# A change to a kernel

A Trainium2 kernel in raw Bass. Each change is traced through the code before it is run; then its result is given, and at the end why.

## The inputs

From the reference program:

~~~python
kernel_name = 'mk_vit_tower_d2_tok_img256_r4_19ad4b'
~~~

The reference program's inputs, by name, type and shape:

~~~text
x: float32 [2, 64, 64, 64]
L0_tok_conv1_w: float32 [16, 64]
L0_tok_conv1_b: float32 [16]
L0_tok_bn_gamma: float32 [16]
L0_tok_bn_beta: float32 [16]
L0_tok_bn_mean: float32 [16]
L0_tok_bn_var: float32 [16]
L0_tok_conv2_w: float32 [9, 16]
L0_tok_conv2_b: float32 [9]
L0_attn_Wq: float32 [64, 64]
L0_attn_bq: float32 [64]
L0_attn_Wk: float32 [64, 64]
L0_attn_bk: float32 [64]
L0_attn_Wv: float32 [64, 64]
L0_attn_bv: float32 [64]
L0_attn_beta: float32 [2]
L0_ffn_Wr: float32 [64, 8]
L0_ffn_W1s: float32 [64, 256]
L0_ffn_b1s: float32 [256]
L0_ffn_W2s: float32 [256, 64]
L0_ffn_b2s: float32 [64]
L0_ffn_W1p: float32 [8, 64, 256]
L0_ffn_b1p: float32 [8, 256]
L0_ffn_W2p: float32 [8, 256, 64]
L0_ffn_b2p: float32 [8, 64]
L1_attn_Wqkv: float32 [64, 192]
L1_attn_bqkv: float32 [192]
L1_ffn_ln1_w: float32 [64]
L1_ffn_ln2_w: float32 [64]
L1_ffn_wq: float32 [64, 64]
L1_ffn_wk: float32 [32, 64]
L1_ffn_wv: float32 [32, 64]
L1_ffn_wo: float32 [64, 64]
L1_ffn_router_w: float32 [8, 64]
L1_ffn_w1: float32 [8, 170, 64]
L1_ffn_w2: float32 [8, 64, 170]
L1_ffn_w3: float32 [8, 170, 64]
~~~

## The kernel

This version passes the check below. Parts that the changes do not touch are left out, as marked.

~~~python
from contextlib import ExitStack
import numpy as np
import concourse.bass as bass
from concourse import mybir
ALU = mybir.AluOpType
ACT = mybir.ActivationFunctionType
F32 = mybir.dt.float32
BF16 = mybir.dt.bfloat16
AX = mybir.AxisListType
P = 128
B = 2
C = 64
S = 64
N = C * S
NT = N // P
T = B * NT
QB = 512
NQ = N // QB
SUB = QB // P
# ... lines 20 to 24 left out
NH, NKV, HD = 4, 2, 16
ALPHA = float(np.float32(0.99))
NEG = -1e30
def stage_semaphores(nc, ctx, prefix):
    taken = []
    def zero():
        nc.clear_and_free_semaphores(taken)
        nc.all_engine_barrier()
    ctx.callback(zero)
    def sem(name):
        taken.append(nc.alloc_semaphore(prefix + name))
        return taken[-1]
    return sem
# ... lines 38 to 40 left out
    CH = B * N // QB
    with ExitStack() as ctx:
        sb = lambda n, s, d=F32: ctx.enter_context(nc.sbuf_tensor(n, s, d))
        ps = lambda n, s, d=F32: ctx.enter_context(nc.psum_tensor(n, s, d))
        sem = stage_semaphores(nc, ctx, "")
        rows = [sb(f"x_rows{i}", [P, B, NT, S + 2]) for i in range(3)]
        xc = sb("x_chan", [C, B * N])
# ... lines 48 to 58 left out
        zeroed = [sem(f"zeroed{i}") for i in range(3)]
# ... lines 60 to 66 left out
        half = CH // 2
# ... lines 68 to 95 left out
            def _(pe):
                pe.wait_ge(small_in, 64)
                for n in range(CH + 1):
                    if n < CH:
                        if n % half == 0:
                            pe.wait_ge(xc_in[n // half], 16)
                        if n >= 2:
                            pe.wait_ge(y_ready, n - 1)
                        pe.matmul(y_ps[n % 2][:, :], w1[:, :], xc[:, n * QB:(n + 1) * QB],
                                  start=True, stop=True).then_inc(y_mm, 1)
                    if n:
                        m = n - 1
                        if m >= 2:
                            pe.wait_ge(wd_ready, m - 1)
                        pe.wait_ge(y_ready, m + 1)
                        pe.matmul(wd_ps[m % 2][:, :], w2[:, :], y[:, m % 2, :],
                                  start=True, stop=True).then_inc(wd_mm, 1)
            @block.scalar
            def _(act):
                act.wait_ge(bn_ready, 1)
                act.activation(bn[:, 6:7], bn[:, 5:6], ACT.Sqrt).then_inc(bn_ready, 1)
                act.wait_ge(bn_ready, 5)
                for n in range(CH + 1):
                    if n < CH:
                        act.wait_ge(y_mm, n + 1)
                        if n >= 2:
                            act.wait_ge(wd_mm, n - 1)
                        act.activation(y[:, n % 2, :], y_ps[n % 2][:, :], ACT.Relu, bias=bn[:, 7:8],
                                       scale=bn[:, 6:7]).then_inc(y_ready, 1)
                    if n:
                        m = n - 1
                        act.wait_ge(wd_mm, m + 1)
                        act.activation(wd[:, m // half, (m % half) * QB:(m % half + 1) * QB], wd_ps[m % 2][:, :],
                                       ACT.Identity, bias=b2[:, 0:1]).then_inc(wd_ready, 1)
# ... lines 130 to 150 left out
            def _(pool):
                pool.memset(rows[2][:, :, :, :], 0.0).then_inc(zeroed[2], 1)
                taps(pool, g_step, prod_g, DVE_T, NT)
            @block.vector
            def _(dve):
                dve.memset(rows[1][:, :, :, 0:S + 2:S + 1], 0.0).then_inc(zeroed[1], 1)
                dve.memset(rows[0][:, :, :, :], 0.0).then_inc(zeroed[0], 1)
                dve.wait_ge(small_in, 64)
                dve.tensor_scalar(bn[:, 5:6], bn[:, 4:5], 1e-5, None, ALU.add).then_inc(bn_ready, 1)
                dve.wait_ge(bn_ready, 2)
                dve.reciprocal(bn[:, 5:6], bn[:, 6:7]).then_inc(bn_ready, 1)
                dve.wait_ge(bn_ready, 3)
                dve.tensor_tensor(bn[:, 6:7], bn[:, 5:6], bn[:, 1:2], ALU.mult)
                dve.tensor_tensor(bn[:, 7:8], bn[:, 0:1], bn[:, 3:4], ALU.subtract).then_inc(bn_ready, 1)
                dve.wait_ge(bn_ready, 4)
                dve.scalar_tensor_tensor(out=bn[:, 7:8], in0=bn[:, 7:8], scalar=bn[:, 6:7], in1=bn[:, 2:3],
                                         op0=ALU.mult, op1=ALU.add).then_inc(bn_ready, 1)
                taps(dve, v_step, prod_v, 0, DVE_T)
def norm_stage(nc, name, H, XT, ident, centred, eps, gain=None, U=None, paired=False, load=None):
    turns = U is None
    G = 16
    NG = T // G
    W = B * C if paired else C
    with ExitStack() as ctx:
        sb = lambda n, s, d=F32: ctx.enter_context(nc.sbuf_tensor(name + n, s, d))
        sem = stage_semaphores(nc, ctx, name)
        xc = sb("centred", [P, NG, G // 2, 2, C])
        sq = sb("squares", [P, 2, G // 2, 2, C])
        st = sb("stats", [P, 4, 2, G])
        tr_ps = [ctx.enter_context(nc.psum_tensor(f"{name}tr_ps{i}", [W, G * C // W // 4, QB], F32)) for i in range(2)]
        v_step, sq_ready, sd_ready = sem("v_step"), sem("sq_ready"), sem("sd_ready")
        xn_ready, transposed, xt_ready = sem("xn_ready"), sem("transposed"), sem("xt_ready")
        var_ready, xc_ready = sem("var_ready"), sem("xc_ready")
# ... lines 184 to 188 left out
        wide = lambda i, k: stat(i, k).unsqueeze(3).broadcast_to([P, G // 2, 2, C])
# ... lines 190 to 245 left out
            def _(pe):
                for g in range(NG if turns else 0):
                    pe.wait_ge(xn_ready, g + 1)
                    if g >= 2:
                        pe.wait_ge(xt_ready, g - 1)
                    for i in range(G * C // W):
                        if paired:
                            tile = xc[:, g, i, :, :].rearrange("p b c -> p (b c)")
                        else:
                            tile = xc[:, g, i // 2, i % 2, :]
                        mm = pe.transpose(tr_ps[g % 2][:, i // 4, (i % 4) * P:(i % 4 + 1) * P], tile, ident[:, :])
                    mm.then_inc(transposed, 1)
MAX_ROW = 32
BIAS_ROWS = MAX_ROW + 3
QUERY_PARTS, KEY_PARTS = (0, 0, 1, 0, 2, 1), (0, 1, 0, 2, 0, 1)
def attention0_steps():
    steps = [("k", c) for c in range(N // 1024)] + [("q", 0)]
# ... lines 263 to 297 left out
def attention0_stage(nc, t, H, XT, identb):
    steps = attention0_steps()
    blocks = B * NQ
    PROBS = 4
    setup = [s for s in steps if s[0] in "kqv"]
    with ExitStack() as ctx:
        sb = lambda n, s, d=F32: ctx.enter_context(nc.sbuf_tensor("at0_" + n, s, d))
        ps = lambda n, s, d=F32: ctx.enter_context(nc.psum_tensor("at0_" + n, s, d))
        sem = stage_semaphores(nc, ctx, "at0_")
# ... lines 307 to 315 left out
        bias, beta, bv = sb("bias", [P, 2]), sb("beta", [P, 1]), sb("bias_v", [P, C])
        probs = sb("probs", [P, PROBS, 2, QB])
# ... lines 318 to 322 left out
        rec, scaled = sb("rec", [P, SUB]), sb("scaled", [P, SUB, C])
        exp_ps = [ps(f"exp_ps{i}", [P, 2, QB]) for i in range(2)]
        max_ps = ps("max_ps", [P, 2, QB])
        o_ps = ps("o_ps", [P, QB])
        fin_ps = ps("fin_ps", [P, QB])
        w_in, table_in, rows_zero, nm_zero = sem("w_in"), sem("table_in"), sem("rows_zero"), sem("nm_zero")
# ... lines 329 to 335 left out
        o_copied, fin_mm, fin_read, fin_step = sem("o_copied"), sem("fin_mm"), sem("fin_read"), sem("fin_step")
        scratch = [nc.dram_tensor(f"at0_bias_part{i}", (P, P), BF16, kind="Internal").ap() for i in range(3)]
        turned = fin_ps[0:C + BIAS_ROWS, :].bitcast(BF16)
        fin = fin_ps[:, 0:SUB * (C + 1)].rearrange("p (s c) -> p s c", s=SUB)
        loads_w = 8
        half = lambda a, rows=C: slice(a * C, a * C + rows)
# ... lines 342 to 629 left out
    steps, units, slots_done, exp_done, tile_done = [], [], [], [], []
    pe = act = dve = pool = 0.0
    roped, rows_ready, closed_at = {}, {}, {}
    turned = pv = out = fin = 0
# ... lines 634 to 638 left out
    pv_end, out_end, rows, closed = {}, {}, 0, 0
# ... lines 640 to 699 left out
        at, _, kind = min((r for r in ready if r[0] <= soonest + 0.05), key=lambda r: r[1])
# ... lines 701 to 754 left out
def attention1_stage(nc, t, U, XT, ident, identb):
    steps = attention1_steps()
    blocks = len(BLOCK_ORDER)
    ROWS, M_PARTS, PROBS = 6 * HD, 3, 4
# ... lines 759 to 774 left out
    with ExitStack() as ctx:
        sb = lambda n, s, d=F32: ctx.enter_context(nc.sbuf_tensor("at1_" + n, s, d))
        ps = lambda n, s, d=F32: ctx.enter_context(nc.psum_tensor("at1_" + n, s, d))
        sem = stage_semaphores(nc, ctx, "at1_")
# ... lines 779 to 787 left out
        probs = sb("probs", [P, PROBS, 2, QB])
# ... lines 789 to 797 left out
        o_ps = ps("o_ps", [P, QB])
        w_in, filled, slot_mm, slot_done = sem("w_in"), sem("filled"), sem("slot_mm"), sem("slot_done")
# ... lines 800 to 802 left out
        pv_mm, o_copied = sem("pv_mm"), sem("o_copied")
        rec_ready, head_step, ones_in = sem("rec_ready"), sem("head_step"), sem("ones_in")
        half = lambda a: slice(a * C, (a + 1) * C)
        loads = [(w[half(0), :], t["at1_w"]), (w[half(1), :], t["at1_w"]), (cos[:, :, :], t["at1_cos"]),
                 (sin[:, :, :], t["at1_sin"]), (wo[:, :], t["at1_wo"]), (mask[:, :, :], t["causal_mask"])]
# ... lines 808 to 855 left out
        with nc.Block() as block:
            @block.sync
            def _(sp):
                for dst, src in loads:
                    sp.dma_start(dst, src).then_inc(w_in, 16)
                sp.dma_start(ones, t["at1_ones"].broadcast_to([M_PARTS, B * NKV * N])).then_inc(ones_in, 16)
                for g, (im, q) in enumerate(BLOCK_ORDER):
                    sp.wait_ge(nm_copied, g + 1)
                    for p in range(M_PARTS):
                        row = QT[ROWS + p:ROWS + p + 1, im, q, :, :].rearrange("p h (s t) -> p (h s) t", s=SUB)
                        sp.dma_start(row, nm_t[p * R:(p + 1) * R, :]).then_inc(rows_in, 16)
                sp.wait_ge(rows_in, 16 * M_PARTS * blocks)
# ... lines 868 to 950 left out
            def _(act):
                slot = units = 0
                act.wait_ge(filled, 2)
                for step, n, i in steps:
# ... lines 955 to 972 left out
                    elif step == "exp":
# ... lines 974 to 978 left out
                        act.activation(probs[:, units % PROBS, :, c0:QB], exp_ps[slot % 2][:, :, c0:QB], ACT.Exp,
                                       scale=HD ** -0.5).then_inc(slot_done, 1)
# ... lines 981 to 1064 left out
GATE_PARTS, BIAS_PARTS = (0, 0, 0, 1, 1, 2), (0, 1, 2, 0, 1, 0)
# ... lines 1066 to 1069 left out
    steps = [("logits", 0, 0)]
# ... lines 1071 to 1092 left out
class ExpertWeights:
    def __init__(self, nc, ctx, name, t, size, shared, gated):
        sb = lambda n, s, d=F32: ctx.enter_context(nc.sbuf_tensor(name + n, s, d))
        sem = stage_semaphores(nc, ctx, name + "load_")
# ... lines 1097 to 1102 left out
        self.tensors = wr, w1, w2, pick, rank, b1, b2
        self.router_in, self.w_in = sem("router_in"), sem("w_in")
        half = lambda a: slice(a * C, a * C + C)
# ... lines 1106 to 1111 left out
        self.loads = len(self.rest)
    def load(self, sp):
        for dst, src in self.router:
            sp.dma_start(dst, src).then_inc(self.router_in, 16)
        for dst, src in self.rest:
            sp.dma_start(dst, src).then_inc(self.w_in, 16)
def moe_stage(nc, name, H, XT, ident, identb, weights, size, shared, gated, denom_eps, residual=None, out=None):
    E = NE + shared
    NB = N // QB
# ... lines 1121 to 1124 left out
    parts = (0, 1, 2) if gated else GATE_PARTS
    GR = len(parts) * E
    GK = C
    steps = moe_steps(PER, shared)
    gates_to = lambda n: n // PER * (PER - shared) + max(n % PER - shared + 1, 0)
    with ExitStack() as ctx:
        sb = lambda n, s, d=F32: ctx.enter_context(nc.sbuf_tensor(name + n, s, d))
        ps = lambda n, s, d=F32: ctx.enter_context(nc.psum_tensor(name + n, s, d))
        sem = stage_semaphores(nc, ctx, name)
# ... lines 1134 to 1142 left out
        col = sb("cols", [P, 4, T])
        act_out = sb("act_out", [P, 2, B, QB]) if gated else None
        hid = sb("hidden", [P, HB, TPU, B, QB])
        o_sb = sb("o_sb", [P, QB])
        up = [ps(f"up{i}", [P, B, QB]) for i in range(2)]
        gate_ps = ps("gate_ps", [P, B, QB])
        o_ps = ps("o_ps", [P, QB])
        fin_ps = ps("fin_ps", [P, QB])
        router_in, w_in = weights.router_in, weights.w_in
# ... lines 1152 to 1155 left out
        cols_ready, turned, gate_in = sem("cols_ready"), sem("turned"), sem("gate_in")
# ... lines 1157 to 1159 left out
        o_copied, fin_mm, fin_read, mixed = sem("o_copied"), sem("fin_mm"), sem("fin_read"), sem("mixed")
        out_written = sem("out_written")
        half = lambda a, rows=C: slice(a * C, a * C + rows)
        fin = fin_ps[:, :].rearrange("p (s b c) -> p s b c", s=SUB, b=B)
        turned_ps = fin_ps[:, :].bitcast(BF16)
        by_tile = lambda x: x.rearrange("p (b t) c -> p t b c", b=B)
        first_ps, later_ps = (gate_ps[:, 0, :], gate_ps[:, 1, :]), (o_ps, fin_ps)
        late = [SUB + i * (NT - SUB) // LATE_LOGITS for i in range(LATE_LOGITS + 1)]
        def gating(eng, stepped, blocks):
# ... lines 1169 to 1176 left out
            def wide(a):
                return a.unsqueeze(2).broadcast_to([P, a.shape[1], NE])
# ... lines 1179 to 1182 left out
            for nb in blocks:
# ... lines 1184 to 1231 left out
                first = 0
# ... lines 1233 to 1238 left out
        with nc.Block() as block:
            @block.sync
            def _(sp):
                if not gated:
                    sp.wait_ge(b2_step, 5)
                    for a in range(2):
                        for i, part in enumerate(BIAS_PARTS):
                            sp.dma_start(b2_rows[a * C + i * E:a * C + (i + 1) * E, :],
                                         b2_part[part][:, :]).then_inc(b2_in, 16)
                if out is not None:
                    image = lambda x, b, nb: x[:, (b * NT + nb * SUB) * C:(b * NT + (nb + 1) * SUB) * C]
                    for nb in range(NB):
                        sp.wait_ge(mixed, 2 * (nb + 1))
                        for b in range(B):
                            sp.dma_start(image(out, b, nb), image(H[:, :, :].rearrange("p t f -> p (t f)"), b, nb)
                                         ).then_inc(out_written, 16)
                    sp.wait_ge(out_written, 16 * B * NB)
                sp.wait_ge(weights.router_in, 16 * 3)
            @block.tensor
            def _(pe):
                fins = turns = 0
                for step, n, i in steps:
                    nb, k = divmod(n, PER)
                    cols = slice(nb * QB, (nb + 1) * QB)
# ... lines 1263 to 1335 left out
            def _(act):
# ... lines 1337 to 1339 left out
                for step, n, i in steps:
                    k = n % PER
                    if step == "logits" and n in (0, LATE_LOGITS):
                        src, t0, t1 = (later_ps, SUB, NT) if n else (first_ps, 0, SUB)
                        act.wait_ge(logits_mm, n + 1)
                        for b in range(B):
                            act.activation(logits[:, B * t0:B * t1, :].rearrange("p (t b) e -> p b t e", b=B)[:, b],
                                           src[b][:, t0 * NE:t1 * NE].rearrange("p (t e) -> p t e", e=NE),
                                           ACT.Copy).then_inc(logits_in, 1)
                        if n == 0:
                            exponentials(slice(0, B * SUB), first_centred)
                            act.wait_ge(w_in, 16 * weights.loads)
                    elif step == "gate" and n == shared + 1:
                        exponentials(slice(B * SUB, T), rest_centred)
                    elif step == "up" and not gated:
# ... lines 1355 to 1357 left out
                        act.activation(hid[:, n % HB, i, :, :], up[i][:, :, :], ACT.Gelu,
                                       bias=b1[:, 2 * k + i:2 * k + i + 1]).then_inc(hid_ready, 1)
# ... lines 1360 to 1364 left out
                    elif step == "turn":
                        act.wait_ge(turned, n + 1)
                        act.activation(gate_t[:, n * QB:(n + 1) * QB], turned_ps[:, 0:QB], ACT.Copy).then_inc(gate_in, 1)
                    elif step == "out":
                        act.wait_ge(down_mm, (n + 1) * PER)
                        if n:
                            act.wait_ge(fin_mm, n)
                        act.activation(o_sb[:, :], o_ps[:, :], ACT.Copy).then_inc(o_copied, 1)
            @block.gpsimd
            def _(pool):
                pool.memset(gate_cols[:, :, :], 0.0).then_inc(cols_zero, 1)
                pool.memset(gate[:, :, :], 1.0).then_inc(cols_zero, 1)
                if residual is not None:
                    for nb in range(NB):
                        blk = slice(nb * SUB, (nb + 1) * SUB)
                        pool.wait_ge(mixed, 2 * nb + 1)
                        pool.tensor_tensor(by_tile(H[:, :, :])[:, blk], by_tile(H[:, :, :])[:, blk],
                                           by_tile(residual[:, :, :])[:, blk], ALU.add).then_inc(mixed, 1)
            @block.vector
            def _(dve):
                if not gated:
                    dve.wait_ge(w_in, 16 * weights.loads)
# ... lines 1387 to 1396 left out
                for step, n, i in steps:
# ... lines 1398 to 1403 left out
                    elif step == "up" and i == 1 and gated:
# ... lines 1405 to 1408 left out
                        dve.tensor_tensor(hid[:, n % HB, 0, :, :], act_out[:, n % 2, :, :], up[1][:, :, :],
                                          ALU.mult).then_inc(hid_ready, 1)
                    elif step == "gate":
# ... lines 1412 to 1415 left out
                        dve.tensor_tensor(tile, tile, gate_ps[:, :, :].unsqueeze(1).broadcast_to([P, TPU, B, QB]),
                                          ALU.mult).then_inc(weighted, 1)
# ... lines 1418 to 1421 left out
                    elif step == "fin":
                        blk = slice(n * SUB, (n + 1) * SUB)
                        dve.wait_ge(fin_mm, n + 1)
                        if residual is not None and n:
                            dve.wait_ge(mixed, 2 * n)
                        h = by_tile(H[:, :, :])[:, blk]
                        dve.tensor_tensor(h, h, fin, ALU.add).then_inc(fin_read, 1)
                        if residual is not None:
# ... lines 1430 to 1571 stand in the diff
        H = sb("H", [P, T, C])
        ident = sb("ident", [P, P])
        identb = sb("identb", [P, P], BF16)
        gains = sb("gains", [2 * C, 2])
        ident_in, gains_in, ident_cast = (
            ctx.enter_context(nc.semaphore(n)) for n in ("ident_in", "gains_in", "ident_cast"))
        with nc.Block() as block:
            @block.sync
            def _(sp):
                sp.dma_start(ident[:, :], t["ident"]).then_inc(ident_in, 16)
                for a in range(2):
                    sp.dma_start(gains[a * C:(a + 1) * C, :], t["gains"]).then_inc(gains_in, 16)
                sp.wait_ge(gains_in, 32)
            @block.vector
            def _(dve):
                dve.wait_ge(ident_in, 16)
                dve.tensor_copy(identb[:, :], ident[:, :]).then_inc(ident_cast, 1)
                dve.wait_ge(ident_cast, 1)
        involution_stage(nc, t, H)
        with ExitStack() as c2:
            XT = c2.enter_context(nc.sbuf_tensor("XT", [B * C, N], F32))
            norm_stage(nc, "ln1_", H, XT, ident, True, 1e-5, paired=True)
            attention0_stage(nc, t, H, XT, identb)
        with ExitStack() as c2:
            XT = c2.enter_context(nc.sbuf_tensor("XT2", [B * C, N], F32))
# ... lines 1597 to 1614 stand in the diff
            weights = ExpertWeights(nc, c2, "moe1_", t, F1, 0, True)
            norm_stage(nc, "rms2_", U, XT, ident, False, 1e-6, gain=gains[:, 1:2], paired=True, load=weights.load)
            moe_stage(nc, "moe1_", U, XT, ident, identb, weights, F1, 0, True, 1e-9, residual=H, out=out)
def bias_table():
    n = np.arange(N, dtype=np.float64)
    return np.stack([f(2 * np.pi * n / period) for period in (24.0, 720.0) for f in (np.cos, np.sin)]
                    ).astype(np.float32)
def key_bias_rows():
    table = bias_table()
    low_type = mybir.dt.np(BF16)
    parts, rest = [], table
    for _ in range(3):
        parts.append(rest.astype(low_type))
        rest = rest - parts[-1].astype(np.float32)
    rows = np.zeros((2, BIAS_ROWS, N), low_type)
    rows[:, 0:4 * len(KEY_PARTS)] = np.concatenate([parts[k] for k in KEY_PARTS])
    rows[0, MAX_ROW:MAX_ROW + 3] = 1
    tiles = rows.reshape(2, BIAS_ROWS, NT // 2, 2, P)
    out = np.zeros((2, C + BIAS_ROWS, NT // 2, P), low_type)
    out[:, 0:BIAS_ROWS], out[:, C:] = tiles[:, :, :, 0], tiles[:, :, :, 1]
# ... lines 1635 to 1645 stand in the diff
    return {"at1_cos": np.cos(angle), "at1_sin": np.sin(angle)}
def causal_masks():
    n = np.arange(P)
    after = (n[None, :] > n[:, None]) * np.float32(NEG)
    return np.stack([after, after.T], 1).astype(mybir.dt.np(BF16))
def output_rows(wo):
    a = np.zeros((NH, 32, NH, C + 1), np.float32)
# ... lines 1653 to 1671 left out
def layouts(i):
    f = lambda n: np.asarray(i[n])
    x = f("x")
    a = {
# ... lines 1676 to 1687 left out
        "at0_table": bias_table().reshape(P, -1),
        **key_bias_rows(),
        "rank": np.arange(NE, 0, -1, dtype=np.float32)[None],
        "moe0_router": f("L0_ffn_Wr"),
        "moe0_w1": joined_units(np.concatenate([f("L0_ffn_W1s")[None], f("L0_ffn_W1p")]).transpose(1, 0, 2)
                                ).reshape(C, -1, 2, P),
        "moe0_w2": unit_rows(np.concatenate([f("L0_ffn_W2s")[None], f("L0_ffn_W2p")])),
# ... lines 1695 to 1703 stand in the diff
        "at1_wo": output_rows(f("L1_ffn_wo")),
        **rotary_tables(),
        "causal_mask": causal_masks(),
        "at1_ones": np.ones((1, B * NKV * N), mybir.dt.np(BF16)),
        "moe1_router": f("L1_ffn_router_w").T,
        "moe1_w1": np.stack([joined_units(f(n).transpose(2, 0, 1)) for n in ("L1_ffn_w1", "L1_ffn_w3")], 2),
# ... lines 1710 to 1727 left out
~~~

## The check

Each version is built for the chip and then run in the instruction-level simulator with its race detector on. The run must end, and the outputs must be finite and agree with the reference within bounds. A version can fail by a data race, a semaphore race, a deadlock, NaN or inf, wrong values, a read of memory that it has not written, or a refusal by the build. The simulator fills memory that was never written with NaN and refuses most reads of bytes that still belong to an earlier tile.

## Change 1, to the kernel above

~~~diff
--- before.py
+++ after.py
@@ -1430,142 +1430,274 @@
                             dve.wait_ge(fin_read, n + 1)
                             dve.sem_inc(mixed, 1)
                 dve.wait_ge(fin_read, NB)
-def linear_attention_stage(nc, t, H, XT):
-    NBL = 2 * NQ
+class LinearWeights:
+    def __init__(self, nc, ctx, t):
+        sb = lambda n, s, d=F32: ctx.enter_context(nc.sbuf_tensor("lin_" + n, s, d))
+        sem = stage_semaphores(nc, ctx, "lin_load_")
+        wq, wk, wkv = sb("wq", [P, P]), sb("wk", [P, P]), sb("wkv", [P, 4 * C])
+        b_qk, b_kv = sb("b_qk", [P, 2]), sb("b_kv", [P, 4 * C])
+        decay, q_decay, k_decay = sb("decay", [P, 3 * P]), sb("q_decay", [P, 2 * P]), sb("k_decay", [P, 2])
+        self.tensors = wq, wk, wkv, b_qk, b_kv, decay, q_decay, k_decay
+        self.w_in = sem("w_in")
+        self.loads = [(wq[:, :], t["lin_wq"]), (wk[:, :], t["lin_wk"]), (wkv[:, :], t["lin_wkv"]), (b_qk[:, :], t["lin_b_qk"]),
+                      (b_kv[:, :], t["lin_b_kv"].broadcast_to([P, 4 * C])), (decay[:, :], t["lin_decay"]),
+                      (q_decay[:, :], t["lin_q_decay"].broadcast_to([P, 2 * P])), (k_decay[:, :], t["lin_k_decay"])]
+    def load(self, sp):
+        for dst, src in self.loads:
+            sp.dma_start(dst, src).then_inc(self.w_in, 16)
+def linear_attention_stage(nc, H, U, XT, ident, gain, weights):
+    L = 2 * P
+    CH = N // L
+    NB = CH // 2
+    BUFS = 3
+    ADD, CENTRE, FIRST, SCALE, SECOND, LAST, TURN = 3, 4, 5, 6, 7, 8, 9
+    steps = 2 * (NB - 1) + TURN + 1
     with ExitStack() as ctx:
         sb = lambda n, s, d=F32: ctx.enter_context(nc.sbuf_tensor("lin_" + n, s, d))
         ps = lambda n, s, d=F32: ctx.enter_context(nc.psum_tensor("lin_" + n, s, d))
         sem = stage_semaphores(nc, ctx, "lin_")
-        w = sb("w", [C, 3 * C])
-        b_qk = sb("b_qk", [P, 1])
-        b_kv = sb("b_kv", [P, 2 * C])
-        decay = sb("decay", [P, P])
-        q_decay = sb("q_decay", [C, P])
-        k_decay = sb("k_decay", [P, 1])
-        BUFS = 3
-        q_t, k_t, qd_t = (sb(n, [C, BUFS, QB]) for n in ("q_t", "k_t", "qd_t"))
-        kv = sb("kv", [P, BUFS, SUB, 2 * C])
-        kd = sb("kd", [P, 2, SUB, C])
-        pr = sb("probs", [P, 2, SUB, P])
-        state = sb("state", [C, B, NT + 1, C])
-        qk_ps, kv_ps = ps("qk_ps", [P, 2, QB]), ps("kv_ps", [P, 2, SUB, 2 * C])
-        sc_ps, st_ps, out_ps = ps("sc_ps", [P, SUB, P]), ps("st_ps", [C, SUB, C]), ps("out_ps", [P, SUB, C])
-        w_in, proj, q_ready, k_ready, kv_ready, kd_ready, qd_ready = (
-            sem(n) for n in ("w_in", "proj", "q_ready", "k_ready", "kv_ready", "kd_ready", "qd_ready"))
-        scored, pr_ready, st_mm, st_ready, out_mm, out_read, zeroed = (
-            sem(n) for n in ("scored", "pr_ready", "st_mm", "st_ready", "out_mm", "out_read", "zeroed"))
-        loads = [(w[:, :], t["lin_w"]), (b_qk[:, :], t["lin_b_qk"]), (b_kv[:, :], t["lin_b_kv"].broadcast_to([P, 2 * C])),
-                 (decay[:, :], t["lin_decay"]), (q_decay[:, :], t["lin_q_decay"].broadcast_to([C, P])),
-                 (k_decay[:, :], t["lin_k_decay"])]
-        first = lambda n: (n % B) * N + (n // B) * QB
+        wq, wk, wkv, b_qk, b_kv, decay, q_decay, k_decay = weights.tensors
+        b_q = sb("b_q", [P, 1])
+        q_t, k_t, qd_t = (sb(n, [P, BUFS, L]) for n in ("q_t", "k_t", "qd_t"))
+        kv = sb("kv", [P, BUFS, 2, 2, B, C])
+        kd = sb("kd", [P, 2, 2, B, C])
+        pr = sb("probs", [P, 2, B, 3 * P])
+        state = sb("state", [P, BUFS, P])
+        o_sb = sb("o_sb", [P, 2, L])
+        xc, xn = sb("centred", [P, 2, SUB, B, C]), sb("scaled", [P, 2, SUB, B, C])
+        sq = sb("squares", [P, 2, SUB, B, C])
+        st = sb("stats", [P, 2, 6, SUB, B])
+        qk_ps, kv_ps = ps("qk_ps", [P, 2, L]), ps("kv_ps", [P, 2, 2, B, C])
+        sc_ps, st_ps = ps("sc_ps", [P, B, QB]), ps("st_ps", [P, QB])
+        o_ps, fin_ps, tr_ps = ps("o_ps", [P, QB]), ps("fin_ps", [P, QB]), ps("tr_ps", [P, QB])
+        qk_mm, kv_mm, q_ready, k_ready, kv_ready = sem("qk_mm"), sem("kv_mm"), sem("q_ready"), sem("k_ready"), sem("kv_ready")
+        kd_ready, qd_ready, scored, pr_ready = sem("kd_ready"), sem("qd_ready"), sem("scored"), sem("pr_ready")
+        st_mm, st_ready, zeroed, b_ready = sem("st_mm"), sem("st_ready"), sem("zeroed"), sem("b_ready")
+        out_mm, o_copied, fin_mm, added = sem("out_mm"), sem("o_copied"), sem("fin_mm"), sem("added")
+        summed, mean_ready, xc_ready, sq_ready = sem("summed"), sem("mean_ready"), sem("xc_ready"), sem("sq_ready")
+        var_ready, sd_ready, rec_ready, u_ready = sem("var_ready"), sem("sd_ready"), sem("rec_ready"), sem("u_ready")
+        sq2_ready, ms_ready, rms_ready, rec2_ready = sem("sq2_ready"), sem("ms_ready"), sem("rms_ready"), sem("rec2_ready")
+        xn_ready, turned, xt_ready, var_sum, ms_sum = sem("xn_ready"), sem("turned"), sem("xt_ready"), sem("var_sum"), sem("ms_sum")
+        half = lambda a: slice(a * C, (a + 1) * C)
+        cols = lambda kt: slice(0, L) if kt == 0 else slice(L, L + P)
+        by_tile = lambda x: x[:, :, :].rearrange("p (b t) c -> p t b c", b=B)
+        wide = lambda j, i: st[:, j % 2, i, :, :].unsqueeze(3).broadcast_to([P, SUB, B, C])
+        def block_at(n, stage):
+            j, odd = divmod(n - stage, 2)
+            return j if not odd and 0 <= j < NB else None
         with nc.Block() as block:
             @block.sync
             def _(sp):
-                for dst, src in loads:
-                    sp.dma_start(dst, src).then_inc(w_in, 16)
+                sp.wait_ge(weights.w_in, 16 * len(weights.loads))
             @block.tensor
             def _(pe):
-                pe.wait_ge(w_in, 16 * len(loads))
-                for n in range(NBL + 2):
-                    if n < NBL:
-                        if n >= 2:
-                            pe.wait_ge(q_ready, n - 1)
-                            pe.wait_ge(k_ready, n - 1)
-                            pe.wait_ge(kv_ready, n - 1)
-                        x = XT[:, first(n):first(n) + QB]
-                        pe.matmul(qk_ps[:, n % 2, :], w[:, 0:2 * C], x, start=True, stop=True)
-                        for i in range(SUB):
-                            mm = pe.matmul(kv_ps[:, n % 2, i, :], x[:, i * P:(i + 1) * P], w[:, C:3 * C],
-                                           start=True, stop=True)
-                        mm.then_inc(proj, 1)
-                    if 1 <= n <= NBL:
-                        m = n - 1
+                pe.wait_ge(weights.w_in, 16 * len(weights.loads))
+                for n in range(steps):
+                    if n < CH:
+                        x = XT[:, n * L:(n + 1) * L]
+                        if n:
+                            pe.wait_ge(q_ready, n)
+                            pe.wait_ge(k_ready, n)
+                        pe.matmul(qk_ps[:, 0, :], wq[:, :], x, start=True, stop=True)
+                        pe.matmul(qk_ps[:, 1, :], wk[:, :], x, start=True, stop=True).then_inc(qk_mm, 1)
+                        if n:
+                            pe.wait_ge(kv_ready, n)
+                        for i in range(2):
+                            mm = pe.matmul(kv_ps[:, i, :, :, :].rearrange("p k b c -> p (k b c)"), x[:, i * P:(i + 1) * P],
+                                           wkv[:, :], start=True, stop=True)
+                        mm.then_inc(kv_mm, 1)
+                    m = n - 1
+                    if 0 <= m < CH:
                         pe.wait_ge(q_ready, m + 1)
                         pe.wait_ge(k_ready, m + 1)
                         if m:
                             pe.wait_ge(pr_ready, m)
-                            pe.wait_ge(st_ready, m)
-                        for i in range(SUB):
-                            mm = pe.matmul(sc_ps[:, i, :], k_t[:, m % BUFS, i * P:(i + 1) * P],
-                                           q_t[:, m % BUFS, i * P:(i + 1) * P], start=True, stop=True)
+                        for kt in range(2):
+                            for a in range(B):
+                                mm = pe.matmul(sc_ps[:, a, cols(kt)], k_t[half(a), m % BUFS, kt * P:(kt + 1) * P],
+                                               q_t[half(a), m % BUFS, kt * P:L], start=True, stop=True)
                         mm.then_inc(scored, 1)
                         pe.wait_ge(kd_ready, m + 1)
-                        for i in range(SUB):
-                            mm = pe.matmul(st_ps[:, i, :], kd[:, m % 2, i, :], kv[:, m % BUFS, i, C:2 * C],
-                                           start=True, stop=True)
+                        pe.wait_ge(kv_ready, m + 1)
+                        if m:
+                            pe.wait_ge(st_ready, m)
+                        for i in range(2):
+                            mm = pe.matmul(st_ps[:, 0:P], kd[:, m % 2, i, :, :].rearrange("p b c -> p (b c)"),
+                                           kv[:, m % BUFS, i, 1, :, :].rearrange("p b c -> p (b c)"), start=(i == 0),
+                                           stop=(i == 1))
                         mm.then_inc(st_mm, 1)
-                    if n >= 2:
-                        m = n - 2
+                    m = n - 2
+                    if 0 <= m < CH:
                         pe.wait_ge(pr_ready, m + 1)
-                        pe.wait_ge(st_ready, m + 1)
                         pe.wait_ge(qd_ready, m + 1)
                         if m:
-                            pe.wait_ge(out_read, m)
+                            pe.wait_ge(st_ready, m)
+                            pe.wait_ge(o_copied, m)
+                            pe.matmul(o_ps[:, 0:L], state[:, m % BUFS, :], qd_t[:, m % BUFS, :], start=True, stop=False)
+                        for kt in range(2):
+                            for a in range(B):
+                                mm = pe.matmul(o_ps[half(a), kt * P:L], kv[:, m % BUFS, kt, 1, a, :], pr[:, m % 2, a, cols(kt)],
+                                               start=(m == 0 and kt == 0), stop=(kt == 1))
+                        mm.then_inc(out_mm, 1)
+                    m = n - ADD
+                    if 0 <= m < CH:
+                        pe.wait_ge(o_copied, m + 1)
+                        if m:
+                            pe.wait_ge(added, m)
+                        for i in range(2):
+                            mm = pe.transpose(fin_ps[:, i * P:(i + 1) * P], o_sb[:, m % 2, i * P:(i + 1) * P], ident[:, :])
+                        mm.then_inc(fin_mm, 1)
+                    j = block_at(n, TURN)
+                    if j is not None:
+                        pe.wait_ge(xn_ready, j + 1)
+                        if j:
+                            pe.wait_ge(xt_ready, j)
                         for i in range(SUB):
-                            pe.matmul(out_ps[:, i, :], pr[:, m % 2, i, :], kv[:, m % BUFS, i, C:2 * C],
-                                      start=True, stop=False)
-                            mm = pe.matmul(out_ps[:, i, :], qd_t[:, m % BUFS, i * P:(i + 1) * P],
-                                           state[:, m % B, (m // B) * SUB + i, :], start=False, stop=True)
-                        mm.then_inc(out_mm, 1)
+                            mm = pe.transpose(tr_ps[:, i * P:(i + 1) * P], xn[:, j % 2, i, :, :].rearrange("p b c -> p (b c)"),
+                                              ident[:, :])
+                        mm.then_inc(turned, 1)
             @block.scalar
             def _(act):
-                act.wait_ge(w_in, 16 * len(loads))
-                for n in range(NBL):
-                    act.wait_ge(proj, n + 1)
-                    if n >= BUFS:
-                        act.wait_ge(scored, n - BUFS + 1)
-                    act.wait_ge(q_ready, n + 1)
-                    act.activation(k_t[:, n % BUFS, :], qk_ps[C:2 * C, n % 2, :], ACT.Identity,
-                                   bias=b_qk[C:2 * C, :]).then_inc(k_ready, 1)
-                    act.wait_ge(kv_ready, n + 1)
-                    if n >= 2:
-                        act.wait_ge(st_mm, n - 1)
-                    act.activation(kd[:, n % 2, :, :], kv[:, n % BUFS, :, 0:C], ACT.Copy,
-                                   scale=k_decay[:, 0:1]).then_inc(kd_ready, 1)
+                act.wait_ge(weights.w_in, 16 * len(weights.loads))
+                act.activation(b_q[:, :], b_qk[:, 0:1], ACT.Copy, scale=C ** -0.5).then_inc(b_ready, 1)
+                act.wait_ge(b_ready, 1)
+                for n in range(steps):
+                    if n < CH:
+                        act.wait_ge(qk_mm, n + 1)
+                        if n >= BUFS:
+                            act.wait_ge(scored, n - BUFS + 1)
+                            act.wait_ge(qd_ready, n - BUFS + 1)
+                        act.activation(q_t[:, n % BUFS, :], qk_ps[:, 0, :], ACT.Identity, bias=b_q[:, :],
+                                       scale=C ** -0.5).then_inc(q_ready, 1)
+                        act.activation(k_t[:, n % BUFS, :], qk_ps[:, 1, :], ACT.Identity, bias=b_qk[:, 1:2]).then_inc(k_ready, 1)
+                    j = block_at(n, FIRST)
+                    if j is not None:
+                        act.wait_ge(xc_ready, j + 1)
+                        if j:
+                            act.wait_ge(var_sum, j)
+                        act.activation(sq[:, 0, :, :, :], xc[:, j % 2, :, :, :], ACT.Square).then_inc(sq_ready, 1)
+                        act.wait_ge(var_ready, j + 1)
+                        act.activation(st[:, j % 2, 2, :, :], st[:, j % 2, 1, :, :], ACT.Sqrt).then_inc(sd_ready, 1)
+                    j = block_at(n, SECOND)
+                    if j is not None:
+                        act.wait_ge(u_ready, j + 1)
+                        if j:
+                            act.wait_ge(ms_sum, j)
+                        act.activation(sq[:, 1, :, :, :], by_tile(U)[:, j * SUB:(j + 1) * SUB], ACT.Square).then_inc(sq2_ready, 1)
+                        act.wait_ge(ms_ready, j + 1)
+                        act.activation(st[:, j % 2, 4, :, :], st[:, j % 2, 3, :, :], ACT.Sqrt).then_inc(rms_ready, 1)
+                    m = n - 2
+                    if 0 <= m < CH:
+                        act.wait_ge(out_mm, m + 1)
+                        if m >= 2:
+                            act.wait_ge(fin_mm, m - 1)
+                        act.activation(o_sb[:, m % 2, :], o_ps[:, 0:L], ACT.Copy).then_inc(o_copied, 1)
+                    j = block_at(n, TURN)
+                    if j is not None:
+                        act.wait_ge(turned, j + 1)
+                        act.activation(XT[:, j * QB:(j + 1) * QB], tr_ps[:, :], ACT.Copy, scale=gain).then_inc(xt_ready, 1)
+            @block.gpsimd
+            def _(pool):
+                pool.wait_ge(weights.w_in, 16 * len(weights.loads))
+                for n in range(steps):
+                    if n < CH:
+                        pool.wait_ge(q_ready, n + 1)
+                        if n >= BUFS:
+                            pool.wait_ge(out_mm, n - BUFS + 1)
+                        pool.tensor_tensor(qd_t[:, n % BUFS, :], q_t[:, n % BUFS, :], q_decay[:, :], ALU.mult).then_inc(qd_ready, 1)
+                        pool.wait_ge(kv_ready, n + 1)
+                        if n >= 2:
+                            pool.wait_ge(st_mm, n - 1)
+                        pool.tensor_tensor(kd[:, n % 2, :, :, :].rearrange("p i b c -> p i (b c)"),
+                                           kv[:, n % BUFS, :, 0, :, :].rearrange("p i b c -> p i (b c)"),
+                                           k_decay[:, :].unsqueeze(2).broadcast_to([P, 2, B * C]), ALU.mult).then_inc(kd_ready, 1)
+                    j = block_at(n, CENTRE)
+                    if j is not None:
+                        rows = slice(j * SUB, (j + 1) * SUB)
+                        pool.wait_ge(mean_ready, j + 1)
+                        if j >= 2:
+                            pool.wait_ge(u_ready, j - 1)
+                        pool.tensor_tensor(xc[:, j % 2, :, :, :], by_tile(H)[:, rows], wide(j, 0), ALU.add).then_inc(xc_ready, 1)
+                    j = block_at(n, SCALE)
+                    if j is not None:
+                        rows = slice(j * SUB, (j + 1) * SUB)
+                        pool.wait_ge(rec_ready, j + 1)
+                        pool.wait_ge(xc_ready, j + 1)
+                        pool.tensor_tensor(by_tile(U)[:, rows], xc[:, j % 2, :, :, :], wide(j, 2), ALU.mult).then_inc(u_ready, 1)
+                    j = block_at(n, LAST)
+                    if j is not None:
+                        rows = slice(j * SUB, (j + 1) * SUB)
+                        pool.wait_ge(rec2_ready, j + 1)
+                        pool.wait_ge(u_ready, j + 1)
+                        if j >= 2:
+                            pool.wait_ge(turned, j - 1)
+                        pool.tensor_tensor(xn[:, j % 2, :, :, :], by_tile(U)[:, rows], wide(j, 4), ALU.mult).then_inc(xn_ready, 1)
             @block.vector
             def _(dve):
-                dve.memset(state[:, :, 0, :], 0.0).then_inc(zeroed, 1)
+                dve.memset(state[:, :, :], 0.0).then_inc(zeroed, 1)
                 dve.wait_ge(zeroed, 1)
-                dve.wait_ge(w_in, 16 * len(loads))
-                for n in range(NBL + 2):
-                    if n < NBL:
-                        dve.wait_ge(proj, n + 1)
+                dve.wait_ge(weights.w_in, 16 * len(weights.loads))
+                for n in range(steps):
+                    if n < CH:
+                        dve.wait_ge(kv_mm, n + 1)
                         if n >= BUFS:
                             dve.wait_ge(out_mm, n - BUFS + 1)
-                        dve.tensor_scalar(q_t[:, n % BUFS, :], qk_ps[0:C, n % 2, :], b_qk[0:C, :], C ** -0.5, ALU.add,
-                                          ALU.mult).then_inc(q_ready, 1)
-                        dve.tensor_tensor(kv[:, n % BUFS, :, :], kv_ps[:, n % 2, :, :],
-                                          b_kv[:, :].unsqueeze(1).broadcast_to([P, SUB, 2 * C]),
-                                          ALU.add).then_inc(kv_ready, 1)
-                        dve.wait_ge(q_ready, n + 1)
-                        dve.tensor_tensor(qd_t[:, n % BUFS, :].rearrange("c (i q) -> c i q", i=SUB),
-                                          q_t[:, n % BUFS, :].rearrange("c (i q) -> c i q", i=SUB),
-                                          q_decay[:, :].unsqueeze(1).broadcast_to([C, SUB, P]),
-                                          ALU.mult).then_inc(qd_ready, 1)
-                    if 1 <= n <= NBL:
-                        m = n - 1
+                            dve.wait_ge(st_mm, n - BUFS + 1)
+                            dve.wait_ge(kd_ready, n - BUFS + 1)
+                        dve.tensor_tensor(kv[:, n % BUFS, :, :, :, :].rearrange("p i k b c -> p i (k b c)"),
+                                          kv_ps[:, :, :, :, :].rearrange("p i k b c -> p i (k b c)"),
+                                          b_kv[:, :].unsqueeze(1).broadcast_to([P, 2, 4 * C]), ALU.add).then_inc(kv_ready, 1)
+                    m = n - 1
+                    if 0 <= m < CH:
                         dve.wait_ge(scored, m + 1)
                         if m >= 2:
                             dve.wait_ge(out_mm, m - 1)
-                        dve.tensor_tensor(pr[:, m % 2, :, :], sc_ps[:, :, :],
-                                          decay[:, :].unsqueeze(1).broadcast_to([P, SUB, P]),
-                                          ALU.mult).then_inc(pr_ready, 1)
+                        dve.tensor_tensor(pr[:, m % 2, :, :], sc_ps[:, :, 0:3 * P],
+                                          decay[:, :].unsqueeze(1).broadcast_to([P, B, 3 * P]), ALU.mult).then_inc(pr_ready, 1)
                         dve.wait_ge(st_mm, m + 1)
-                        for i in range(SUB):
-                            c = (m // B) * SUB + i
-                            ins = dve.scalar_tensor_tensor(out=state[:, m % B, c + 1, :], in0=state[:, m % B, c, :],
-                                                           scalar=float(ALPHA ** P), in1=st_ps[:, i, :],
-                                                           op0=ALU.mult, op1=ALU.add)
-                            if i < SUB - 1:
-                                ins.then_inc(zeroed, 1)
-                                dve.wait_ge(zeroed, m * (SUB - 1) + i + 2)
+                        if m:
+                            dve.wait_ge(st_ready, m)
+                            dve.wait_ge(out_mm, m - 1)
+                        for a in range(B):
+                            ins = dve.scalar_tensor_tensor(out=state[half(a), (m + 1) % BUFS, half(a)],
+                                                           in0=state[half(a), m % BUFS, half(a)], scalar=float(ALPHA ** L),
+                                                           in1=st_ps[half(a), half(a)], op0=ALU.mult, op1=ALU.add)
                         ins.then_inc(st_ready, 1)
-                    if n >= 2:
-                        m = n - 2
-                        dve.wait_ge(out_mm, m + 1)
-                        tile = first(m) // P
-                        dve.tensor_tensor(H[:, tile:tile + SUB, :], H[:, tile:tile + SUB, :], out_ps[:, :, :],
-                                          ALU.add).then_inc(out_read, 1)
+                    m = n - ADD
+                    if 0 <= m < CH:
+                        dve.wait_ge(fin_mm, m + 1)
+                        h = by_tile(H)[:, 2 * m:2 * m + 2]
+                        dve.tensor_tensor(h, h, fin_ps[:, 0:L].rearrange("p (i b c) -> p i b c", i=2, b=B), ALU.add).then_inc(added, 1)
+                    j = block_at(n, CENTRE)
+                    if j is not None:
+                        dve.wait_ge(added, 2 * j + 2)
+                        if j >= 2:
+                            dve.wait_ge(xn_ready, j - 1)
+                        dve.tensor_reduce(st[:, j % 2, 5, :, :], by_tile(H)[:, j * SUB:(j + 1) * SUB], AX.X, ALU.add).then_inc(summed, 1)
+                        dve.wait_ge(summed, j + 1)
+                        dve.tensor_scalar(st[:, j % 2, 0, :, :], st[:, j % 2, 5, :, :], -1.0 / C, None, ALU.mult).then_inc(mean_ready, 1)
+                    j = block_at(n, FIRST)
+                    if j is not None:
+                        dve.wait_ge(sq_ready, j + 1)
+                        dve.tensor_reduce(st[:, j % 2, 5, :, :], sq[:, 0, :, :, :], AX.X, ALU.add).then_inc(var_sum, 1)
+                        dve.wait_ge(var_sum, j + 1)
+                        dve.tensor_scalar(st[:, j % 2, 1, :, :], st[:, j % 2, 5, :, :], 1.0 / C, 1e-5, ALU.mult,
+                                          ALU.add).then_inc(var_ready, 1)
+                    j = block_at(n, SCALE)
+                    if j is not None:
+                        dve.wait_ge(sd_ready, j + 1)
+                        dve.reciprocal(st[:, j % 2, 2, :, :], st[:, j % 2, 2, :, :]).then_inc(rec_ready, 1)
+                    j = block_at(n, SECOND)
+                    if j is not None:
+                        dve.wait_ge(sq2_ready, j + 1)
+                        dve.tensor_reduce(st[:, j % 2, 5, :, :], sq[:, 1, :, :, :], AX.X, ALU.add).then_inc(ms_sum, 1)
+                        dve.wait_ge(ms_sum, j + 1)
+                        dve.tensor_scalar(st[:, j % 2, 3, :, :], st[:, j % 2, 5, :, :], 1.0 / C, 1e-6, ALU.mult,
+                                          ALU.add).then_inc(ms_ready, 1)
+                    j = block_at(n, LAST)
+                    if j is not None:
+                        dve.wait_ge(rms_ready, j + 1)
+                        dve.reciprocal(st[:, j % 2, 4, :, :], st[:, j % 2, 4, :, :]).then_inc(rec2_ready, 1)
 def tower(nc, t, out):
     with ExitStack() as ctx:
         sb = lambda n, s, d=F32: ctx.enter_context(nc.sbuf_tensor(n, s, d))
@@ -1597,18 +1729,16 @@
             weights = ExpertWeights(nc, c2, "moe0_", t, F0, 1, False)
             norm_stage(nc, "ln2_", H, XT, ident, True, 1e-5, paired=True, load=weights.load)
             moe_stage(nc, "moe0_", H, XT, ident, identb, weights, F0, 1, False, 0.0)
-        with ExitStack() as c2:
-            XT = c2.enter_context(nc.sbuf_tensor("XT3", [C, T * P], F32))
-            norm_stage(nc, "ln3_", H, XT, ident, True, 1e-5)
-            linear_attention_stage(nc, t, H, XT)
         final_stages(nc, t, H, ident, identb, gains, out)
 def final_stages(nc, t, H, ident, identb, gains, out):
     with ExitStack() as ctx:
         U = ctx.enter_context(nc.sbuf_tensor("U", [P, T, C], F32))
-        norm_stage(nc, "ln4_", H, None, ident, True, 1e-5, U=U)
         with ExitStack() as c2:
-            XT = c2.enter_context(nc.sbuf_tensor("XT4", [B * C, N], F32))
-            norm_stage(nc, "rms1_", U, XT, ident, False, 1e-6, gain=gains[:, 0:1], paired=True)
+            XT = c2.enter_context(nc.sbuf_tensor("XT3", [B * C, N], F32))
+            with ExitStack() as c3:
+                weights = LinearWeights(nc, c3, t)
+                norm_stage(nc, "ln3_", H, XT, ident, True, 1e-5, paired=True, load=weights.load)
+                linear_attention_stage(nc, H, U, XT, ident, gains[:, 0:1], weights)
             attention1_stage(nc, t, U, XT, ident, identb)
         with ExitStack() as c2:
             XT = c2.enter_context(nc.sbuf_tensor("XT5", [B * C, N], F32))
@@ -1635,11 +1765,18 @@
     out = out.reshape(2, C + BIAS_ROWS, N // 2)
     return {"at0_k_exp_rows": out[0], "at0_k_max_rows": out[1]}
 def decay_tables():
-    n = np.arange(P, dtype=np.float64)
-    between = n[None, :] - n[:, None]
-    return {"lin_decay": np.where(between >= 0, ALPHA ** np.maximum(between, 0), 0.0).astype(np.float32),
-            "lin_q_decay": (ALPHA ** (n + 1)).astype(np.float32)[None],
-            "lin_k_decay": (ALPHA ** (P - 1 - n)).astype(np.float32)[:, None]}
+    n, q = np.arange(P, dtype=np.float64), np.arange(2 * P, dtype=np.float64)
+    between = q[None, :] - n[:, None]
+    decay = np.where(between >= 0, ALPHA ** np.maximum(between, 0), 0.0)
+    return {"lin_decay": np.concatenate([decay, decay[:, :P]], 1).astype(np.float32),
+            "lin_q_decay": (ALPHA ** (q + 1)).astype(np.float32)[None],
+            "lin_k_decay": (ALPHA ** (2 * P - 1 - q)).astype(np.float32).reshape(2, P).T}
+def for_both_images(*parts):
+    a = np.zeros((B, C, len(parts), B, C), np.float32)
+    for i, w in enumerate(parts):
+        for b in range(B):
+            a[b, :, i, b, :] = w
+    return a.reshape(B * C, len(parts) * B * C)
 def rotary_tables():
     inv = 1.0 / 10000.0 ** (np.arange(0, HD, 2, dtype=np.float32) / HD)
     angle = np.outer(np.arange(N, dtype=np.float32), inv).reshape(NT, P, HD // 2).transpose(1, 0, 2)
@@ -1695,9 +1832,11 @@
         "moe0_pick": gate_picks(F0, 1),
         "moe0_b1": np.concatenate([f("L0_ffn_b1s")[None], f("L0_ffn_b1p")]).reshape(-1, P).T,
         "moe0_b2": np.concatenate([f("L0_ffn_b2p"), f("L0_ffn_b2s")[None]]),
-        "lin_w": f("L1_attn_Wqkv"),
-        "lin_b_qk": f("L1_attn_bqkv")[:2 * C, None],
-        "lin_b_kv": f("L1_attn_bqkv")[None, C:],
+        "lin_wq": for_both_images(f("L1_attn_Wqkv")[:, :C]),
+        "lin_wk": for_both_images(f("L1_attn_Wqkv")[:, C:2 * C]),
+        "lin_wkv": for_both_images(f("L1_attn_Wqkv")[:, C:2 * C], f("L1_attn_Wqkv")[:, 2 * C:]),
+        "lin_b_qk": np.tile(f("L1_attn_bqkv")[:2 * C].reshape(2, C).T, (B, 1)),
+        "lin_b_kv": np.repeat(f("L1_attn_bqkv")[C:].reshape(2, 1, C), B, 1).reshape(1, -1),
         **decay_tables(),
         "gains": np.stack([f("L1_ffn_ln1_w"), f("L1_ffn_ln2_w")], 1),
         "at1_w": np.concatenate([f("L1_ffn_wq"), f("L1_ffn_wk"), f("L1_ffn_wv")]).T,
~~~

### Trace

1. The hunks in order.
 - `LinearWeights` is new. It holds eight SBUF tensors and one semaphore `w_in`.
 - `linear_attention_stage` is rewritten with L=256, CH=16, NB=8, BUFS=3. Its `steps` is 2*7+9+1=24. It now includes the residual add, the layer norm into U, the rms norm and the transposes back into XT. It uses 34 semaphores and PSUM `qk_ps`, `kv_ps`, `sc_ps`, `st_ps`, `o_ps`, `fin_ps`, `tr_ps`.
 - `tower` loses the old `ln3_` and linear calls.
 - `final_stages` drops `ln4_` and `rms1_` and calls paired `ln3_` plus the new stage, on XT3 [128, 4096].
 - `decay_tables` is widened to 256 queries, `for_both_images` is added, and the `lin_*` layouts change.

2. PSUM space. `qk_ps` is 2*256*4 = 2 KiB, one bank. `kv_ps` holds 512 fp32, one bank. `sc_ps` takes two banks, and `st_ps`, `o_ps`, `fin_ps`, `tr_ps` one each. The total is 8, which fits exactly. In SBUF, H, U and XT take 16 KiB each, and the stage's own tensors take a few tens of KiB. There is no pressure.

3. Weights and tables. `decay` is [128, 384], the 256-wide table followed by its first 128 columns. `cols(1)` is 256:384, and it pairs keys 128+n with queries 128..255, whose differences are those of `decay[:, :P]`. `k_decay` is reshaped (2, P).T, so column i belongs to key tile i. The state carries `ALPHA ** L`. `for_both_images` gives block-diagonal weights, so projection rows are (b c). The arithmetic holds.

4. Do the score matmuls put two row tiles into one bank? For a=0 the operands start at partition 0 and the output goes to `sc_ps[:, 0]`. For a=1 they start at partition 64 and the output goes to `sc_ps[:, 1]`. Each row tile has its own bank, which satisfies the PSUM page of the Trainium skill: different row tiles may not access the same bank at the same time.

5. Accumulation in `o_ps`. For m=0, `start=(m == 0 and kt == 0)` clears quadrants 0-1 for a=0 and 2-3 for a=1, and kt=1 adds over columns 128:256. For m>0, the state matmul with `start=True` covers all 128 partitions and the rest accumulate. By the skill's PSUM rule of clearing per bank × quadrant, nothing is lost.

6. State slots. Step m writes slot (m+1)%3, last read by the output matmul of m-2. `dve.wait_ge(out_mm, m - 1)` covers that read. The matmul of m waits `st_ready` ≥ m, which is the write of its slot. The off-diagonal blocks stay at the memset's zero.

7. Is XT overwritten too early? ACT writes block j (chunks 2j, 2j+1) at step 9+2j, after `turned` ≥ j+1. That increment is on a transpose behind the projections of those chunks in the PE queue, and PE matmuls complete in order. XT is safe.

8. Operands on GpSimd: `q_t`, `q_decay`, `qd_t`, `kv`, `k_decay`, `kd`, H, U, `xc`, `xn`, `st`. All are in SBUF, so that engine's ban on PSUM is respected.

9. Progress in the first trips.
 - n=0: PE projects chunk 0, ACT makes q_t and k_t, DVE makes kv, Pool makes qd and kd.
 - n=1: scores and state product of 0. DVE increments `pr_ready` and `st_ready` to 1.
 - n=2: output of 0, and ACT copies it (`o_copied`=1).
 - n=3: PE transposes 0 (`fin_mm`=1) and DVE adds (`added`=1). DVE's kv write for n=3 wants `out_mm` ≥ 1, given at n=2.
 - n=4: `added`=2, then DVE CENTRE j=0 wants `added` ≥ 2 and gets it. `mean_ready`=1 and Pool gives `xc_ready`=1.
 - n=5: FIRST j=0. ACT gives `sq_ready`=1, DVE gives `var_ready`=1, ACT gives `sd_ready`=1.
 - n=6: CENTRE j=1 (j<2, no `xn_ready` wait). SCALE j=0: DVE gives `rec_ready`=1, Pool writes U, `u_ready`=1.
 - n=7: FIRST j=1, then SECOND j=0. `sq2_ready`=1, `ms_ready`=1, `rms_ready`=1.
 No wait so far depends on something behind it.

10. Step n=8 on DVE. The order in the loop body is kv, scores, add, CENTRE, FIRST, SCALE, SECOND, LAST. `block_at(8, CENTRE)` is divmod(4, 2) = (2, 0), so j=2. `block_at(8, SCALE)` gives j=1, and `block_at(8, LAST)` gives j=0. With j=2, CENTRE issues `dve.wait_ge(added, 6)` and then `dve.wait_ge(xn_ready, j - 1)`, which is `xn_ready` ≥ 1. Can that be met from what precedes it?

11. The only increment of `xn_ready` is Pool's in LAST. For block 0 it sits at n=8 behind `pool.wait_ge(rec2_ready, j + 1)`, so `rec2_ready` ≥ 1. The only increment of `rec2_ready` is DVE's `dve.reciprocal(st[:, j % 2, 4, :, :], ...)` in its LAST block. The first of these has j=0 at n=8, and it stands after CENTRE in the same trip. At n=6 and n=7, LAST gives (-1, 0) and (-1, 1), both None. So no earlier increment exists.

12. Is there a second way round? Before its LAST, Pool also passes CENTRE j=2 (`mean_ready` ≥ 3) at n=8. That value also comes from DVE after the blocked wait, so Pool does not even reach LAST. DVE's queue is in order, and its wait stands before both the mean and the reciprocal. The cycle is DVE CENTRE(2) → `xn_ready` 1 → Pool LAST(0) → `rec2_ready` 1 → DVE LAST(0), behind CENTRE(2). It is fixed by program order and independent of timing.

13. Would anything else be met before it?
 - The `st[..., 5]` scratch is rewritten only after the chain `mean_ready` → `xc_ready` → `sq_ready`, and later `sq2_ready`, so it is ordered.
 - The kv rewrite waits on `out_mm`, `st_mm` and `kd_ready`.
 - The q_t rewrite waits on `scored` and `qd_ready`, and kd waits on `st_mm`.
 - `sq` slots wait on `var_sum` and `ms_sum`.
 - The insides of `norm_stage` that run `load` are left out. `ExpertWeights` uses the same interface, but no verdict is drawn from those lines.

14. Weighing: arithmetic, banks and slots show no fault in the printed lines before n=8. The wait at DVE CENTRE for j=2 needs an increment that DVE itself enables only later in the same trip, on every schedule. The forecast is a hang in the linear stage, with DVE waiting for `xn_ready` ≥ 1 and Pool for `mean_ready` ≥ 3. ACT and PE stop soon after.

Verdict before the run: it deadlocks (chance of passing: 2 in 100).

### Result

The version deadlocked.

~~~text
DeadlockException: Deadlock detected!
simulate(): machine quiescent with 17 timeline(s) still parked — deadlock:
  Core 0: PL waits for DVE, DVE waits for PL.
  Core 0: PL is stuck at I-11878 (EventSemaphore, just before kernel.py:1620): lin_mean_ready (Sem122) is 2 and must be >= 3. DVE I-12127 (TensorScalarPtr, kernel.py:1678) would add 1, but comes 1 instruction after I-12125, where DVE is stuck; 5 more instructions would add to it.
  Core 0: DVE is stuck at I-12125 (TensorReduce, kernel.py:1676): lin_xn_ready (Sem133)
~~~

## Trying a fix

Steps 10 to 12 found it: Pool wants `lin_mean_ready` 3 at 2, and DVE sits at I-12125 on `lin_xn_ready`, where the message is cut. The repair can guard scratch 5 with an increment before CENTRE(j): SECOND(j-2)'s `ms_ready` marks its last read.

~~~diff
--- before.py
+++ after.py
@@ -1673,5 +1673,5 @@
                         dve.wait_ge(added, 2 * j + 2)
                         if j >= 2:
-                            dve.wait_ge(xn_ready, j - 1)
+                            dve.wait_ge(ms_ready, j - 1)
                         dve.tensor_reduce(st[:, j % 2, 5, :, :], by_tile(H)[:, j * SUB:(j + 1) * SUB], AX.X, ALU.add).then_inc(summed, 1)
                         dve.wait_ge(summed, j + 1)
~~~

For block j, `ms_ready` reaches j-1 at trip 2j+3, before CENTRE at 2j+4, so the cycle opens. Column 0 is free through `xc_ready` and `sq_ready`. The risk is column 4, which the old wait also guarded: ACT rewrites it at 2j+7, after TURN(j-2) at 2j+5 waited for `turned`, behind PE's `xn_ready` wait. DVE and Pool have not run trips after 8, so a hidden race or value error remains possible, but a pass is likely. Chance of passing: 88 in 100.

The patched version passed the check.

The run confirms that `ms_ready` breaks the cycle and that all 24 trips finish with no race or wrong value reported; the patched version was not run on a chip. It cures the fault and keeps the two-slot `st`. It gives up no part of the change: Vector waits on its own `tensor_scalar` from the trip before. Columns 1 to 4 now rest on waits elsewhere, as with `turned` for column 4.

## Why change 1 failed

The deciding rule comes from the code: each engine's stream is in order, so a wait that precedes its own enabler in that stream is never met. Before the change, the norms ran in separate `norm_stage` calls outside this trip loop, so no wait of the linear stage depended on one of their late steps.

A chip would hang too: the Trainium skill's page on debugging hangs lists an unsatisfiable set of semaphore waits as a usual cause, and this cycle depends on no timing.

The trace in hindsight. The forecast of a deadlock was right. Steps 10 to 12 decided it, and the message bears out step 14 as well, which forecast Pool's wait for `mean_ready`. The five further increments that the message counts are blocks 3 to 7. Step 13 set the left-out `norm_stage` lines aside without resting on them; the result shows that the run got past that stage. The patched version keeps the banks, tables and state rotation of steps 2 to 6, and the check reported no fault in them.

To carry over. When a software pipeline over in-order engine queues guards a reused slot with a wait on a late stage, compare the trip and the position in the loop body where that stage first completes with those of the wait. With two slots, a stage distance of 4 trips and one block every 2 trips, the wait lands in the same trip, ahead of its own enabler. One cure is to wait on the last use that needs guarding, if it comes earlier, and to check that the slot's other columns are ordered by waits that remain.
